# A change to a kernel

A Trainium2 kernel in raw Bass. Each change is traced through the code before it is run; then its result is given, and at the end why.

## The inputs

From the reference program:

~~~python
kernel_name = 'mk_adj_preln_d2_adj_r2_772926'
_drawn_inputs = setup_inputs
def setup_inputs(seed: int=0):
    np.random.seed(seed)
    _w = jnp.asarray
    def _rec_inputs():
        import jax
        import jax.numpy as jnp
        _gk = jax.random.key(seed)
        x = -0.0005207 + 1.001 * jax.random.normal(jax.random.fold_in(_gk, 1), (8192, 128), jnp.float32)
        _a = jax.random.bernoulli(jax.random.fold_in(_gk, 2), 0.000976562, (8192, 8192))
        _a = jnp.logical_or(_a, jnp.swapaxes(_a, -1, -2))
        _a = jnp.logical_or(_a, jnp.eye(8192, dtype=bool))
        _af = _a.astype(jnp.float32)
        adj = _af
        return (x, adj)
    x, adj = _rec_inputs()
    def _L0_gnn_setup():
        import jax, jax.numpy as jnp
        import numpy as np
        N = 4096
        IN_F = 128
        OUT_F = 128
        ATTN_DIM = 2
        NEG_INF = -1e+18
        key = jax.random.key(seed)
        k1, k2, k3, k4, k5 = jax.random.split(key, 5)
        node_feats = jax.random.normal(k1, (N, IN_F), dtype=jnp.float32)
        Ahat = (jax.random.uniform(k2, (N, N)) < 0.01).astype(jnp.float32)
        Ahat = Ahat.at[jnp.arange(N), jnp.arange(N)].set(1.0)
        bound_w = 1.0 / np.sqrt(IN_F)
        bound_wa = 1.0 / np.sqrt(OUT_F)
        bound_a = 1.0 / np.sqrt(2 * ATTN_DIM)
        w = jax.random.uniform(k3, (IN_F, OUT_F), minval=-bound_w, maxval=bound_w, dtype=jnp.float32)
        w_a = jax.random.uniform(k4, (OUT_F, ATTN_DIM), minval=-bound_wa, maxval=bound_wa, dtype=jnp.float32)
        a = jax.random.uniform(k5, (2 * ATTN_DIM, 1), minval=-bound_a, maxval=bound_a, dtype=jnp.float32)
        return {'node_feats': node_feats, 'Ahat': Ahat, 'w': w, 'w_a': w_a, 'a': a}
    _L0_gnn_all = _L0_gnn_setup()
    _L0_gnn_in = {k: v for k, v in _L0_gnn_all.items() if k in ('w', 'w_a', 'a')}
    del _L0_gnn_all
    def _L1_gnn_setup():
        import jax, jax.numpy as jnp
        import numpy as np
        N, F_IN, F_OUT = (4096, 128, 128)
        key = jax.random.key(seed)
        k1, k2, k3, k4 = jax.random.split(key, 4)
        X = jax.random.normal(k1, (N, F_IN), dtype=jnp.float32)
        A = jax.random.uniform(k2, (N, N), dtype=jnp.float32)
        W = jax.random.normal(k3, (F_OUT, F_IN), dtype=jnp.float32) * (1.0 / np.sqrt(F_IN))
        b = jax.random.normal(k4, (F_OUT,), dtype=jnp.float32) * 0.01
        return {'X': X, 'A': A, 'W': W, 'b': b}
    _L1_gnn_all = _L1_gnn_setup()
    _L1_gnn_in = {k: v for k, v in _L1_gnn_all.items() if k in ('W', 'b')}
    del _L1_gnn_all
    return {'x': x, 'adj': adj, 'L0_gnn_w': _L0_gnn_in['w'], 'L0_gnn_w_a': _L0_gnn_in['w_a'], 'L0_gnn_a': _L0_gnn_in['a'], 'L1_gnn_W': _L1_gnn_in['W'], 'L1_gnn_b': _L1_gnn_in['b']}
def setup_inputs(seed=0):
    import zlib
    import numpy as np
    out = dict(_drawn_inputs(seed))
    spreads = {}
    factors = {'L0_gnn_w_a': 8.0, 'L0_gnn_a': 8.0, 'L1_gnn_b': 6.058}
    for name, (base, spread) in spreads.items():
        noise = np.random.default_rng([zlib.crc32(name.encode()), seed]).standard_normal(out[name].shape)
        drawn = base * np.exp(spread * noise) if base else spread * noise
        out[name] = jnp.asarray(drawn.astype(out[name].dtype))
    for name, factor in factors.items():
        out[name] = (out[name] * factor).astype(out[name].dtype)
    return out
~~~

## The kernel

This version passes the check below. Parts that the changes do not touch are left out, as marked.

~~~python
from contextlib import ExitStack
import math
import numpy as np
import concourse.bass as bass
from concourse import mybir
F32, F16, BF16 = mybir.dt.float32, mybir.dt.float16, mybir.dt.bfloat16
U8, U16, U32, I32 = mybir.dt.uint8, mybir.dt.uint16, mybir.dt.uint32, mybir.dt.int32
ALU = mybir.AluOpType
ACT = mybir.ActivationFunctionType
AX = mybir.AxisListType
P = 128
N = 8192
D = 128
T = N // P
BL = 4
SB = T // BL
IW = BL * P
CT = 4
CH = T // CT
OCT = 8
NSTAGE = 4
NMASK = 4
ACT_MASKS = range(3, CH, 2)
EPS = 1e-5
# ... lines 25 to 27 left out
ROUND = float(3 << 22)
TOP = 60
BUCKETS = 3
LOW = TOP - 30 * BUCKETS + 1
M_SCALE = 1024.0
SPREAD = (30 * BUCKETS - 1) * math.log(2.0) - 1.5
NV0 = 2 * D + 2 + BUCKETS
BOUND = 2.0 ** 14 / (math.sqrt(D) * 1.42)
GROUPS = [(0, 1, 0), (1, 1, 0), (2, 1, 1), (3, 1, 1)] + [(2 * p, 2, p) for p in range(2, SB // 2)]
EARLY = [(e + 1) // 2 for e in range(SB - 1)] + [0]
FIRST_L1 = 1
ROW_STEPS = 5
PLACES = {0: [], 1: [13], 2: [-1, 13], 3: [-1, 7, 13], 4: [-1, 3, 7, 13], 5: [-1, 3, 7, 10, 13],
          6: [-1, 2, 4, 7, 10, 13], 7: [-1, 2, 4, 6, 8, 11, 13]}
ROW_PLACES = {
    "act": [dict(evac=0, low=1, sqrt=2, relu=3, store=4, turn=6, high=9),
            dict(evac=2, low=0, sqrt=4, relu=5, store=6, turn=8, high=12)],
    "dve": [dict(low=1, sums=1, stats=2, scales=3, v=9), dict(low=0, sums=2, stats=3, scales=4, v=11)],
    "pe": [dict(turn=5, weigh=7), dict(turn=5, weigh=7)],
}
LATE = 2
def row_parts(engine, octets, c):
    return [k for k, at in ROW_PLACES[engine][octets >= LATE].items() if at == c]
LATE_OCTETS = [(s, o) for s in range(SB) for o in range(EARLY[s], SB // 2)]
def row_order(engine):
    return sorted(ROW_PLACES[engine][0], key=ROW_PLACES[engine][0].get)
def act_masks_through(s, c):
    return len(ACT_MASKS) * s + sum(k <= c for k in ACT_MASKS)
def octets_before(s, first, octets):
    return sum(k // 2 for k in range(first)) + (s - first) * octets
def octets_through_late(s):
    return sum(EARLY) + sum(SB // 2 - o for o in EARLY[:s + 1])
def build(nc, ins, outs):
    adj, x_in, w_in, wT_in, waT_in, a_in, WT_in, b_in = ins
    out = outs
    att_dram = nc.dram_tensor("att_scratch", (P, SB, BL, D), F32, kind="Internal").ap()
    y_dram = nc.dram_tensor("y_scratch", (P, SB, BL, D), F32, kind="Internal").ap()
    ctx = ExitStack()
    def sb(name, shape, dt):
        return ctx.enter_context(nc.sbuf_tensor(name, shape, dt))
    def sem(name):
        return ctx.enter_context(nc.semaphore(name))
    bits = sb("bits", [P, SB, OCT * IW], U8)
    V0 = sb("V0", [P, T, NV0], F16)
    V1 = sb("V1", [P, T, 2 * D], F16)
# ... lines 73 to 75 left out
    unp = sb("unp", [P, 2, 2, OCT * IW // 2], F16)
    ev = sb("ev", [P, BL, NV0], F32)
    num = sb("num", [P, BL, D], F32)
    xb = sb("xb", [P, BL, D], F32)
    yb = sb("yb", [P, BL, D], F32)
    low = sb("low", [P, BL, D], F32)
    ident = sb("ident", [P, P], F32)
    WT = sb("WT", [P, D], F32)
# ... lines 84 to 86 left out
    dall = sb("dall", [P, T], F32)
    sig = sb("sig", [P, 8], F32)
# ... lines 89 to 102 left out
    own = sb("own", [P, BL, D], F32)
    wide_f = sb("wide_f", [P, 1], I32)
    attg = sb("attg", [P, BL, D], F32)
# ... lines 106 to 108 left out
    H = low_half.rearrange("p (t f) -> p t f", f=D)
    X = high_half.rearrange("p (t f) -> p t f", f=D)
    v1f = V1[:, :, :].rearrange("p t f -> p (t f)").bitcast(F32)
    hT = [v1f[:, 512 * k:512 * k + 512] for k in range(2)]
    at = [1024]
    def small(n):
        a = at[0]
        at[0] += n
        return v1f[:, a:a + n]
# ... lines 118 to 154 left out
    ps0 = ctx.enter_context(nc.psum_tensor("ps0", [P, BL, 512], F32))
    ps1 = ctx.enter_context(nc.psum_tensor("ps1", [P, 2, 512], F32))
    psT = ctx.enter_context(nc.psum_tensor("psT", [P, 512], F32))
    psH = ctx.enter_context(nc.psum_tensor("psH", [P, 512], F32))
# ... lines 159 to 175 left out
    mean_cp = sem("mean_cp")
# ... lines 177 to 212 left out
    unpacked = sem("unpacked")
    l1_octet = sem("l1_octet")
# ... lines 215 to 229 left out
    v1_ready = sem("v1_ready")
    l1_low = sem("l1_low")
    l1_scaled = sem("l1_scaled")
    biased = sem("biased")
    own_ready = sem("own_ready")
    own_added = sem("own_added")
# ... lines 236 to 238 left out
    dall_done = sem("dall_done")
    l1_sum = sem("l1_sum")
    y_ready = sem("y_ready")
    y_stored = sem("y_stored")
    tail_x = [sem(f"tail_x{k}") for k in range(2)]
    tail_low = sem("tail_low")
    tail_sum = sem("tail_sum")
    tail_scaled = sem("tail_scaled")
    tail_out = sem("tail_out")
    out_stored = [sem(f"out_stored{k}") for k in range(2)]
    def wait(eng, s, value):
        if not isinstance(value, int) or value > 0:
            eng.wait_ge(s, value)
    def superblocks(eng, body):
        for first, count, octets in GROUPS:
            if count == 1:
                body(first, first, octets)
            else:
                with eng.Fori(first, first + count) as s:
                    body(s, first, octets)
    def wide(v):
        return v.unsqueeze(2).broadcast_to([P, v.shape[1], D])
    def per_block(v):
        return v.unsqueeze(1).broadcast_to([P, BL, D])
    def tail_ps(s):
        return ps0[:, 2 * (s % 2):2 * (s % 2) + 2, :]
    def tail_part(s):
        return ev[:, :, D * (s % 2):D * (s % 2) + D]
    def copy_products(copy, g):
        src = setH[g % 2][:, :, 0:2 * (D + 1)].rearrange("p a (b f) -> p a b f", b=2)
        copy(H[:, 4 * g:4 * g + 4, :].rearrange("p (a b) f -> p a b f", b=2), src[:, :, :, 0:D])
        copy(f[:, 4 * g:4 * g + 4].rearrange("p (a b) -> p a b", b=2), src[:, :, :, D]).then_inc(
            hp_cp if g < 8 else hp_cp2, 1)
# ... lines 272 to 275 left out
    def _(sp):
        for q in range(4):
            sp.dma_start(X[:, 16 * q:16 * q + 16, :],
                         x_in[:, 4 * q:4 * q + 4].rearrange("p s b f -> p (s b) f")).then_inc(x_part[q], 16)
            if q == 0:
                for dst, src in [(wG[:, 0:D], w_in), (wTt, wT_in), (waT[0:2, :], waT_in), (a2[0:2, :], a_in),
                                 (WT[:, :], WT_in), (bias[:, :], b_in)]:
                    sp.dma_start(dst, src).then_inc(weights_in, 16)
        for c in range(NSTAGE):
            sp.dma_start(stage[:, c, :], adj[0, c]).then_inc(adj_landed[c], 16)
        sp.wait_ge(wide_known, 1)
        wide_sp = sp.value_load(wide_f[0:1, 0:1], min_val=0, max_val=1)
        with sp.If(wide_sp > 0):
            with sp.Fori(0, SB) as s:
                for sweep in range(2):
                    with sp.Fori(0, CH) as c:
                        sp.wait_ge(g_free, 2 * CH * s + CH * sweep + c + 1)
                        sp.dma_start(g_adj, adj[s, c]).then_inc(g_landed, 16)
                sp.wait_ge(g_att, s + 1)
                sp.dma_start(att_dram[:, s], attg[:, :, :]).then_inc(g_stored, 16)
            sp.wait_ge(g_stored, 16 * SB + 1)
        def body(s, first, octets):
            for c in range(CH):
                n = CH * s + c
                if not (isinstance(s, int) and n < NSTAGE):
                    wait(sp, mask_ready, n - NSTAGE + 1)
                    wait(sp, byte_ready, n - NSTAGE + 1)
                    sp.dma_start(stage[:, c % NSTAGE, :], adj[s, c]).then_inc(adj_landed[c % NSTAGE], 16)
                if c == 13:
                    wait(sp, biased, s)
                    sp.dma_start(xb[:, :, :], x_in[:, s]).then_inc(x_loaded, 16)
                    with sp.If(wide_sp > 0):
                        wait(sp, att_used, s)
                        sp.dma_start(attg[:, :, :], att_dram[:, s]).then_inc(att_loaded, 16)
        superblocks(sp, body)
        for s in range(SB + 2):
            if s < SB:
                if s == 0:
                    sp.wait_ge(y_stored, 16 * SB)
                    sp.wait_ge(own_ready, SB)
                if s >= 2:
                    sp.wait_ge(out_stored[s % 2], 16 * (s // 2))
                sp.dma_start([xb, num][s % 2][:, :, :], y_dram[:, s]).then_inc(tail_x[s % 2], 16)
            if 1 <= s <= SB:
                sp.wait_ge(tail_out, s)
                sp.dma_start(out[:, s - 1], [xb, num][(s - 1) % 2][:, :, :]).then_inc(out_stored[(s - 1) % 2], 16)
        for k in range(2):
            sp.wait_ge(out_stored[k], 16 * SB // 2)
    @block.gpsimd
    def _(pool):
        nc.gpsimd.memset(ident[:], 0.0).then_inc(pool_consts, 1)
        nc.gpsimd.memset(one[:, :], 1.0)
        pool.wait_ge(pool_consts, 1)
        nc.gpsimd.affine_select(out=ident[:], in_=ident[:], compare_op=ALU.not_equal, fill=1.0, base=0,
                                pattern=[[-1, P]], channel_multiplier=1).then_inc(pool_consts, 1)
        for b in range(BUCKETS):
            nc.gpsimd.memset(cw[:, b:b + 1], 2.0 ** -(TOP - 14 - 30 * b)).then_inc(pool_consts, 1)
        for q in range(4):
            pool.wait_ge(var_done, q + 1)
            nc.gpsimd.tensor_tensor(X[:, 16 * q:16 * q + 16, :], X[:, 16 * q:16 * q + 16, :],
                                    mv[:, 16 * q:16 * q + 16, 0].unsqueeze(2).broadcast_to([P, 16, D]),
                                    ALU.subtract).then_inc(centred, 1)
        pool.wait_ge(kmax_done, 1)
        nc.gpsimd.partition_all_reduce(ext_all, ext, P, bass.bass_isa.ReduceOp.max).then_inc(kall_done, 1)
        for q in range(4):
            pool.wait_ge(v0_hi, q + 1)
            nc.gpsimd.tensor_tensor(V0[:, 16 * q:16 * q + 16, D:2 * D], X[:, 16 * q:16 * q + 16, :],
                                    V0[:, 16 * q:16 * q + 16, 0:D], ALU.subtract).then_inc(v0_lo, 1)
        def rows(s):
            e = s - 1
            if not (isinstance(s, int) and s - 2 < FIRST_L1):
                pool.wait_ge(l1_sum, s - 2)
                nc.gpsimd.tensor_tensor(low[:, :, :], low[:, :, :], wide(dback[:, :]), ALU.mult).then_inc(l1_scaled, 1)
                pool.wait_ge(l1_scaled, s - 2)
                pool.wait_ge(own_added, s - 1)
                nc.gpsimd.tensor_tensor(yb[:, :, :], yb[:, :, :], low[:, :, :], ALU.add).then_inc(y_ready, 1)
            pool.wait_ge(z_ready, e + 1)
            if isinstance(s, int):
                pool.wait_ge(mean_cp, 1)
            nc.gpsimd.tensor_tensor(ev[:, :, 0:D], wide(zero_row[:, :]), per_block(meanh[:, :]),
                                    ALU.mult).then_inc(zrow_done, 1)
            with pool.If(wide_pool > 0):
                pool.wait_ge(att_loaded, 16 * (e + 1))
                pool.wait_ge(row_step, ROW_STEPS * (e + 1))
                nc.gpsimd.tensor_tensor(num[:, :, :], attg[:, :, :],
                                        one[:, :].unsqueeze(2).broadcast_to([P, BL, D]), ALU.mult).then_inc(att_used, 1)
                pool.wait_ge(att_used, e + 1)
            pool.wait_ge(x_loaded, 16 * (e + 1))
            pool.wait_ge(zrow_done, e + 1)
            nc.gpsimd.tensor_tensor(xb[:, :, :], xb[:, :, :], ev[:, :, 0:D], ALU.add).then_inc(xz_ready, 1)
            pool.wait_ge(h_ready, e + 1)
            wait(pool, y_stored, 16 * e)
            nc.gpsimd.tensor_tensor(yb[:, :, :], xb[:, :, :], per_block(bias[:, :]), ALU.add).then_inc(biased, 1)
            pool.wait_ge(v1_hi, e + 1)
            nc.gpsimd.tensor_tensor(V1s[:, e, :, D:2 * D], num[:, :, :], V1s[:, e, :, 0:D],
                                    ALU.subtract).then_inc(v1_ready, 1)
            nc.gpsimd.tensor_tensor(own[:, :, :], num[:, :, :], wide(dself[:, :]), ALU.mult).then_inc(own_ready, 1)
            pool.wait_ge(own_ready, e + 1)
            pool.wait_ge(biased, e + 1)
            nc.gpsimd.tensor_tensor(yb[:, :, :], yb[:, :, :], own[:, :, :], ALU.add).then_inc(own_added, 1)
        pool.wait_ge(wide_known, 1)
        wide_pool = pool.value_load(wide_f[0:1, 0:1], min_val=0, max_val=1)
        rows(1)
        rows(2)
        with pool.Fori(3, SB + 1) as s:
            rows(s)
    @block.scalar
    def _(act):
        act.wait_ge(vec_consts, 2)
        for g in range(16):
            act.wait_ge(tr_done, g + 1)
# ... lines 387 to 398 left out
        def high_parts(q):
            sl = slice(16 * q, 16 * q + 16)
            act.wait_ge(v0_f32, q + 1)
            nc.scalar.activation(V0[:, sl, 0:D], X[:, sl, :], ACT.Copy).then_inc(v0_hi, 1)
        high_parts(0)
        act.wait_ge(wide_known, 1)
# ... lines 405 to 408 left out
        def rows(s, part, before):
            e = s - 1
            if part == "evac":
                act.wait_ge(l0_done, CH * (e + 1))
                wait(act, rowW_done, e)
                nc.scalar.activation(ev[:, :, :], ps0[:, :, 0:NV0], ACT.Copy).then_inc(ev_ready, 1)
            if part == "low" and not (isinstance(s, int) and s - 2 < FIRST_L1):
                act.wait_ge(l1_octet, before)
                wait(act, y_ready, s - 3)
                nc.scalar.activation(low[:, :, :].rearrange("p (a b) f -> p a b f", b=2),
                                     ps1[:, :, :].rearrange("p a (b f) -> p a b f", b=2)[:, :, :, D:2 * D],
                                     ACT.Copy).then_inc(l1_low, 1)
            if part == "sqrt":
                act.wait_ge(sq_ready, e + 1)
                nc.scalar.activation(rs[:, :], sq[:, :], ACT.Sqrt).then_inc(sqrt_done, 1)
            if part == "relu":
                act.wait_ge(rs_ready, e + 1)
                for b in range(BL):
                    last = nc.scalar.activation(num[:, b, :], xb[:, b, :], ACT.Relu, bias=nbias[:, b:b + 1],
                                                scale=rs[:, b:b + 1])
                last.then_inc(h_ready, 1)
            if part == "store" and not (isinstance(s, int) and s < 2):
                if isinstance(s, int) and s == 2:
                    act.wait_ge(own_added, 1)
                else:
                    act.wait_ge(y_ready, s - 2)
                act.dma_start(y_dram[:, s - 2], yb[:, :, :]).then_inc(y_stored, 16)
            if part == "turn":
                act.wait_ge(rowT_done, e + 1)
                nc.scalar.activation(ev[:, :, 0:D], psT[:, :].rearrange("p (b f) -> p b f", b=BL),
                                     ACT.Copy).then_inc(rowT_copied, 1)
            if part == "high":
                act.wait_ge(v_ready, e + 1)
                nc.scalar.activation(V1s[:, e, :, 0:D], num[:, :, :], ACT.Copy).then_inc(v1_hi, 1)
        def body(s, first, octets):
            for c in range(CH):
                n = CH * s + c
                act.wait_ge(adj_landed[c % NSTAGE], 4 * 16 * s + 16 * (c // NSTAGE + 1))
                if c in ACT_MASKS:
                    wait(act, l0_done, n - NMASK + 1)
                    k = CT * c + CT - 1
                    if isinstance(s, int) and s == 0 and c == ACT_MASKS[0]:
                        act.wait_ge(scale_known, 1)
                    nc.scalar.activation(mask[:, c % NMASK, (CT - 1) * IW:CT * IW],
                                         stage[:, c % NSTAGE, (CT - 1) * IW:CT * IW], ACT.Relu,
                                         scale=scale2[:, k:k + 1]).then_inc(act_mask_ready, 1)
                if c < 2:
                    if isinstance(s, int) and s == 0 and c == 0:
                        act.wait_ge(mean_mm, 1)
                        act.wait_ge(v0_f32, 1)
                    dst = bits[:, s, c * CT * IW:(c + 1) * CT * IW]
                else:
                    wait(act, packed, 14 * s + (c - 2) - 1)
                    dst = byte[:, c % 2, :]
                nc.scalar.activation(dst.rearrange("p (a l r) -> p a r l", l=P, r=2),
                                     stage[:, c % NSTAGE, :].rearrange("p (a r l) -> p a r l", l=P, r=2),
                                     ACT.Copy).then_inc(byte_ready, 1)
                if isinstance(s, int) and s == 0 and c in (3, 4, 6):
                    high_parts({3: 1, 4: 2, 6: 3}[c])
                if not (isinstance(s, int) and s == 0):
                    for part in row_parts("act", octets, c):
                        rows(s, part, octets_before(s, first, octets))
        superblocks(act, body)
        for part in row_order("act"):
            rows(SB, part, sum(EARLY))
        act.wait_ge(own_added, SB)
        act.dma_start(y_dram[:, SB - 1], yb[:, :, :]).then_inc(y_stored, 16)
        for s in range(SB):
            act.wait_ge(l1_octet, octets_through_late(s))
            if s >= 2:
                act.wait_ge(tail_out, s - 1)
            nc.scalar.activation(tail_part(s).rearrange("p (a b) f -> p a b f", b=2),
                                 tail_ps(s).rearrange("p a (b f) -> p a b f", b=2)[:, :, :, D:2 * D],
                                 ACT.Copy).then_inc(tail_low, 1)
    @block.tensor
    def _(pe):
        pe.wait_ge(weights_in, 96)
        nc.tensor.matmul(ps1[:, 0, 0:1], waT[0:2, :], a2[0:2, :], start=True, stop=True).then_inc(w_mm, 1)
        pe.wait_ge(g_cp, 1)
        nc.tensor.matmul(ps1[:, 0, 1:2], wTt, wa2, start=True, stop=True).then_inc(w_mm, 1)
        pe.wait_ge(wsq_done, 2)
        pe.wait_ge(vec_consts, 2)
        nc.tensor.matmul(ps1[:, 1, 0:2 * D], ones, wsq, start=True, stop=True).then_inc(w_mm, 1)
        pe.wait_ge(pool_consts, 2)
        pe.wait_ge(g_cp, 2)
# ... lines 494 to 527 left out
                def tile(k, begin, end):
                    pe.wait_ge(g_ready, T * s + k + 1)
                    for b in range(BL):
                        last = nc.tensor.matmul(ps0[:, b, 0:D + 1], g_prob[:, b * P:(b + 1) * P], g_h,
                                                start=begin, stop=end)
                    last.then_inc(g_mm, 1)
# ... lines 534 to 538 left out
        def chunk(s, c):
            n = CH * s + c
            pe.wait_ge(mask_ready, n + 1)
            for t in range(CT):
                k = CT * c + t
                if c in ACT_MASKS and t == CT - 1:
                    pe.wait_ge(act_mask_ready, act_masks_through(s, c))
                for b in range(BL):
                    last = nc.tensor.matmul(ps0[:, b, 0:NV0], mask[:, c % NMASK, t * IW + b * P:t * IW + (b + 1) * P],
                                            V0[:, k, :], start=(k == 0), stop=(k == T - 1))
            last.then_inc(l0_done, 1)
        def octet(sums, count, o, slot, begin, end):
            pe.wait_ge(unpacked, count + 1)
            for t in range(OCT):
                for b in range(BL):
                    last = nc.tensor.matmul(sums[:, b // 2, (b % 2) * 2 * D:(b % 2 + 1) * 2 * D],
                                            unp[:, slot, b % 2, t * 256 + (b // 2) * P:t * 256 + (b // 2 + 1) * P],
                                            V1[:, OCT * o + t, :], start=(begin and t == 0 and b % 2 == 0),
                                            stop=(end and t == OCT - 1), skip_group_check=True)
            return last
        def rows(s, part):
            e = s - 1
            if part == "turn":
                pe.wait_ge(h_ready, e + 1)
                for b in range(BL):
                    last = nc.tensor.transpose(psT[:, b * P:(b + 1) * P], num[:, b, :], ident[:, :])
                last.then_inc(rowT_done, 1)
            if part == "weigh":
                pe.wait_ge(rowT_copied, e + 1)
                wait(pe, v_ready, e)
                for b in range(BL):
                    last = nc.tensor.matmul(psH[:, b * P:(b + 1) * P], ev[:, b, 0:D], WT[:, :],
                                            start=(b == 0), stop=(b == BL - 1), skip_group_check=True)
                last.then_inc(rowW_done, 1)
        def body(s, first, octets):
            for c in range(CH):
                if c == 0:
                    take(s, first, octets, -1)
                    if isinstance(s, int) and s == 0:
                        pe.wait_ge(v0_lo, 1)
                    else:
                        pe.wait_ge(ev_ready, s)
                if isinstance(s, int) and s == 0 and c % 4 == 0 and c:
                    pe.wait_ge(v0_lo, c // 4 + 1)
                chunk(s, c)
                if not (isinstance(s, int) and s == 0):
                    for part in row_parts("pe", octets, c):
                        rows(s, part)
                take(s, first, octets, c)
        def take(s, first, octets, c):
            for o, at in enumerate(PLACES[octets]):
                if at == c:
                    if isinstance(s, int) and s - 2 < FIRST_L1:
                        pe.wait_ge(mean_cp, 1)
                    elif o == 0:
                        pe.wait_ge(l1_sum, s - 2)
                    pe.wait_ge(v1_ready, 2 * o + 2)
                    octet(ps1, octets_before(s, first, octets) + o, o, o % 2, o == 0, o == octets - 1).then_inc(l1_octet, 1)
        superblocks(pe, body)
        for count, (s, o) in enumerate(LATE_OCTETS, sum(EARLY)):
            if o == EARLY[s]:
                wait(pe, tail_sum, s - 1)
                if s == 0:
                    pe.wait_ge(ev_ready, SB)
            if (s, o) == (0, SB // 2 - 1):
                pe.wait_ge(v1_ready, SB)
            octet(tail_ps(s), count, o, count % 2, o == EARLY[s], o == SB // 2 - 1).then_inc(l1_octet, 1)
            for part in {(0, 3): ["turn"], (0, 5): ["weigh"]}.get((s, o), ()):
                rows(SB, part)
    def own_maxima(dve):
        steps = 3 * T + 6
        f_of = f.rearrange("p (c t) -> p c t", t=CT)
        fs_of = fs.rearrange("p (c t) -> p c t", t=CT)
        rstd_of = rstd.rearrange("p (c t) -> p c t", t=CT)
        H_of = H.rearrange("p (c t) f -> p c t f", t=CT)
        def step(ins, n):
            ins.then_inc(g_vec, 1)
            dve.wait_ge(g_vec, n)
        step(nc.vector.tensor_scalar(nf1, ext_all[:, 1:2], 1.0, None, ALU.add), 1)
        nc.vector.tensor_scalar(fs, f, nf1, 0.5, ALU.add, ALU.max).then_inc(g_vec, 1)
        nc.vector.memset(g_max, 0.0).then_inc(g_vec, 1)
        nc.vector.memset(g_h[:, D:D + 1], 1.0).then_inc(g_free, 1)
# ... lines 621 to 671 left out
    def _(dve):
        steps = [0]
        def link(ins):
            steps[0] += 1
            ins.then_inc(vec_step, 1)
            dve.wait_ge(vec_step, steps[0])
        nc.vector.memset(ones, 1.0).then_inc(vec_consts, 1)
        nc.vector.memset(epsc, EPS).then_inc(vec_consts, 1)
        def stats(q):
            dve.wait_ge(x_part[q], 16)
            for t in range(16 * q, 16 * q + 16):
                last = nc.vector.bn_stats(st[:, t, :], X[:, t, :])
            link(last)
            for t in range(16 * q, 16 * q + 16):
                last = nc.vector.bn_aggr(mv[:, t, :], st[:, t, :])
            last.then_inc(var_done, 1)
# ... lines 688 to 728 left out
        def scaled_products(q):
            sl = slice(16 * q, 16 * q + 16)
            nc.vector.tensor_tensor(X[:, sl, :], H[:, sl, :], wide(mS[:, sl]), ALU.mult).then_inc(v0_f32, 1)
# ... lines 732 to 759 left out
        def pack(s, c):
            if c < 2:
                return
            dve.wait_ge(byte_ready, CH * s + c + 1)
            if c >= 4:
                dve.wait_ge(packed, 14 * s + (c - 2) - 1)
            dst = bits[:, s, (c % 2) * CT * IW:(c % 2 + 1) * CT * IW].bitcast(U32)
            nc.vector.scalar_tensor_tensor(dst, byte[:, c % 2, :].bitcast(U32), c // 2, dst,
                                           ALU.logical_shift_left, ALU.bitwise_or).then_inc(packed, 1)
        def unpack(s, o, slot, free):
            wait(dve, l1_octet, free)
            for par in range(2):
                shift = 14 - o - 8 * par
                last = nc.vector.tensor_scalar(
                    unp[:, slot, par, :].bitcast(U32), bits[:, s, :].bitcast(U32), abs(shift), 0x40004000,
                    ALU.logical_shift_left if shift >= 0 else ALU.logical_shift_right, ALU.bitwise_and)
            last.then_inc(unpacked, 1)
        def rows(s, part):
            e = s - 1
            def step(ins, k):
                ins.then_inc(row_step, 1)
                dve.wait_ge(row_step, ROW_STEPS * e + k)
            if part == "sums":
                dve.wait_ge(ev_ready, e + 1)
                wait(dve, own_ready, e)
                nc.vector.tensor_tensor(cprod[:, :, :], ev[:, :, 2 * D + 2:NV0],
                                        cw[:, :].unsqueeze(1).broadcast_to([P, BL, BUCKETS]), ALU.mult)
                step(nc.vector.tensor_tensor(den[:, :], ev[:, :, 2 * D], ev[:, :, 2 * D + 1], ALU.add), 1)
                step(nc.vector.tensor_reduce(cnt[:, :], cprod[:, :, :], AX.X, ALU.add), 2)
                nc.vector.tensor_tensor(num[:, :, :], ev[:, :, 0:D], ev[:, :, D:2 * D], ALU.add)
                step(nc.vector.tensor_scalar(zero_row[:, :], cnt[:, :], 0.0, None, ALU.is_equal), 3)
                nc.vector.scalar_tensor_tensor(den[:, :], den[:, :], sig[:, 2:3], zero_row[:, :], ALU.mult,
                                               ALU.add).then_inc(z_ready, 1)
                dve.wait_ge(z_ready, e + 1)
                step(nc.vector.reciprocal(rden[:, :], den[:, :]), 4)
                step(nc.vector.tensor_tensor(num[:, :, :], num[:, :, :], wide(rden[:, :]), ALU.mult), 5)
            if part == "stats":
                dve.wait_ge(xz_ready, e + 1)
                nc.vector.scalar_tensor_tensor(xb[:, :, :], num[:, :, :], 0.0, xb[:, :, :], ALU.max,
                                               ALU.add).then_inc(x1_ready, 1)
                dve.wait_ge(x1_ready, e + 1)
                for b in range(BL):
                    last = nc.vector.bn_stats(bst[:, b, :], xb[:, b, :])
                last.then_inc(rstat_done, 1)
                dve.wait_ge(rstat_done, 2 * e + 1)
                nc.vector.tensor_scalar(sq[:, BL:2 * BL], cnt[:, :], 1.0, None, ALU.add)
                for b in range(BL):
                    last = nc.vector.bn_aggr(bmv[:, b, :], bst[:, b, :])
                last.then_inc(rstat_done, 1)
                dve.wait_ge(rstat_done, 2 * e + 2)
                nc.vector.tensor_scalar(sq[:, 0:BL], bmv[:, :, 1], EPS, None, ALU.add).then_inc(sq_ready, 1)
            if part == "scales":
                if not (isinstance(s, int) and s - 2 < FIRST_L1):
                    dve.wait_ge(y_ready, s - 2)
                dve.wait_ge(sqrt_done, e + 1)
                nc.vector.reciprocal(rs[:, :], rs[:, :]).then_inc(rs_recip, 1)
                dve.wait_ge(rs_recip, e + 1)
                nc.vector.scalar_tensor_tensor(nbias[:, :], bmv[:, :, 0], -1.0, rs[:, 0:BL], ALU.mult, ALU.mult)
                nc.vector.tensor_copy(dalls[:, e, :], rs[:, BL:2 * BL])
                nc.vector.tensor_scalar(dsig[:, :], rs[:, BL:2 * BL], sig[:, 1:2], None, ALU.mult)
                nc.vector.tensor_scalar(dself[:, :], rs[:, BL:2 * BL], sig[:, 3:4], None, ALU.mult)
                nc.vector.tensor_scalar(dback[:, :], rs[:, BL:2 * BL], sig[:, 4:5], None,
                                        ALU.mult).then_inc(rs_ready, 1)
            if part == "low" and not (isinstance(s, int) and s - 2 < FIRST_L1):
                dve.wait_ge(l1_low, s - 2)
                part4 = low[:, :, :].rearrange("p (a b) f -> p a b f", b=2)
                nc.vector.tensor_tensor(part4, ps1[:, :, :].rearrange("p a (b f) -> p a b f", b=2)[:, :, :, 0:D],
                                        part4, ALU.add).then_inc(l1_sum, 1)
            if part == "v":
                dve.wait_ge(rowW_done, e + 1)
                dve.wait_ge(rs_ready, e + 1)
                nc.vector.tensor_tensor(num[:, :, :], psH[:, :].rearrange("p (b f) -> p b f", b=BL),
                                        wide(dsig[:, :]), ALU.mult).then_inc(v_ready, 1)
        def body(s, first, octets):
            place = {}
            for o, at in enumerate(PLACES[octets]):
                place[at + 1 if at in place else at] = o
            def take(c):
                if c in place:
                    o = place[c]
                    if o == 0:
                        dve.wait_ge(packed, 14 * s)
                    unpack(s - 1, o, o % 2, octets_before(s, first, octets) + (o - 1 if o >= 2 else 0))
            take(-1)
            for c in range(CH):
                n = CH * s + c
                dve.wait_ge(adj_landed[c % NSTAGE], 4 * 16 * s + 16 * (c // NSTAGE + 1))
                wait(dve, l0_done, n - NMASK + 1)
                for t in range(CT - (c in ACT_MASKS)):
                    k = CT * c + t
                    last = nc.vector.tensor_scalar(mask[:, c % NMASK, t * IW:(t + 1) * IW],
                                                   stage[:, c % NSTAGE, t * IW:(t + 1) * IW], 0.0,
                                                   scale2[:, k:k + 1], ALU.is_gt, ALU.mult)
                last.then_inc(mask_ready, 1)
                if isinstance(s, int) and s == 0:
                    if c == 2:
                        count_columns()
                    if c in (2, 3, 6):
                        scaled_products({2: 1, 3: 2, 6: 3}[c])
                    if c == 3:
                        dve.wait_ge(mean_mm, 2)
                        nc.vector.tensor_scalar(meanh[:, :], ps1[:, 0, 128:256], 1.0 / N, 0.0, ALU.mult,
                                                ALU.max).then_inc(mean_cp, 1)
                pack(s, c)
                if not (isinstance(s, int) and s == 0):
                    for part in row_parts("dve", octets, c):
                        rows(s, part)
                take(c)
        superblocks(dve, body)
        def finish(s):
            ybuf = [xb, num][s % 2]
            part = tail_part(s)
            part4 = part.rearrange("p (a b) f -> p a b f", b=2)
            dve.wait_ge(tail_low, s + 1)
            nc.vector.tensor_tensor(part4, tail_ps(s).rearrange("p a (b f) -> p a b f", b=2)[:, :, :, 0:D], part4,
                                    ALU.add).then_inc(tail_sum, 1)
            dve.wait_ge(tail_sum, s + 1)
            dve.wait_ge(dall_done, 1)
            nc.vector.tensor_tensor(part, part, wide(dalls[:, s, :]), ALU.mult).then_inc(tail_scaled, 1)
            dve.wait_ge(tail_scaled, s + 1)
            dve.wait_ge(tail_x[s % 2], 16 * (s // 2 + 1))
            nc.vector.tensor_tensor(ybuf[:, :, :], ybuf[:, :, :], part, ALU.add).then_inc(tail_out, 1)
        dve.wait_ge(packed, 14 * SB)
        for count, (s, o) in enumerate(LATE_OCTETS, sum(EARLY)):
            unpack(s, o, count % 2, max(sum(EARLY), count - 1))
            if s == 0:
                for part in {1: ["low", "sums"], 2: ["stats"], 3: ["scales"], 6: ["v"]}.get(o, ()):
                    rows(SB, part)
            if count > sum(EARLY):
                before, first = LATE_OCTETS[count - sum(EARLY) - 1]
                if before >= 1 and first == EARLY[before]:
                    if before == 1:
                        nc.vector.tensor_scalar(dall[:, :], dall[:, :], sig[:, 4:5], None,
                                                ALU.mult).then_inc(dall_done, 1)
                    finish(before - 1)
        finish(SB - 1)
    ctx.close()
_INS = [("adj", (SB, CH, P, CT * IW)), ("x", (P, SB, BL, D)), ("w", (D, D)), ("wT", (D, D)), ("waT", (2, D)),
        ("a", (2, 1)), ("WT", (D, D)), ("b", (P, D))]
def kernel(x, adj, L0_gnn_w, L0_gnn_w_a, L0_gnn_a, L1_gnn_W, L1_gnn_b):
    import concourse.bacc as bacc
# ... lines 901 to 914 left out
    ins = [nc.dram_tensor(f"{name}_in", shape, F32, kind="ExternalInput").ap() for name, shape in _INS]
    out = nc.dram_tensor("out", (P, SB, BL, D), F32, kind="ExternalOutput").ap()
# ... lines 917 to 921 left out
~~~

## The check

Each version is built for the chip and then run in the instruction-level simulator with its race detector on. The run must end, and the outputs must be finite and agree with the reference within bounds. A version can fail by a data race, a semaphore race, a deadlock, NaN or inf, wrong values, a read of memory that it has not written, or a refusal by the build. The simulator fills memory that was never written with NaN and refuses most reads of bytes that still belong to an earlier tile.

## Change 1, to the kernel above

~~~diff
--- before.py
+++ after.py
@@ -33,12 +33,25 @@
 SPREAD = (30 * BUCKETS - 1) * math.log(2.0) - 1.5
 NV0 = 2 * D + 2 + BUCKETS
 BOUND = 2.0 ** 14 / (math.sqrt(D) * 1.42)
-GROUPS = [(0, 1, 0), (1, 1, 0), (2, 1, 1), (3, 1, 1)] + [(2 * p, 2, p) for p in range(2, SB // 2)]
-EARLY = [(e + 1) // 2 for e in range(SB - 1)] + [0]
-FIRST_L1 = 1
+FIRST_L1 = 2
+GROUPS = [(0, 1, 0), (1, 1, 0), (2, 1, 0), (3, 1, 1)] + [(2 * p, 2, p) for p in range(2, SB // 2)]
+PLACES = {0: [], 1: [13], 2: [-1, 13], 3: [-1, 6, 13], 4: [-1, 3, 7, 13], 5: [-1, 3, 7, 10, 13],
+          6: [-1, 2, 4, 7, 10, 13], 7: [-1, 2, 4, 6, 8, 11, 13]}
+BACKLOG = {3: (6, [(8, 0), (10, 1)]), 4: (5, [(10, 2)])}
+BACKLOG_ROWS = [0, 1, 3, 4]
+FIRST_BACKLOG = 6
 ROW_STEPS = 5
-PLACES = {0: [], 1: [13], 2: [-1, 13], 3: [-1, 7, 13], 4: [-1, 3, 7, 13], 5: [-1, 3, 7, 10, 13],
-          6: [-1, 2, 4, 7, 10, 13], 7: [-1, 2, 4, 6, 8, 11, 13]}
+def sequence(octets):
+    back, extra = BACKLOG.get(octets, (0, []))
+    return sorted([(at, 0, o) for o, at in enumerate(PLACES[octets])] + [(at, back, o) for at, o in extra])
+def taken_by(e):
+    taken = []
+    for first, count, octets in GROUPS:
+        for s in range(first, first + count):
+            for _, back, o in sequence(octets):
+                if (s - back if back else s - 1) == e:
+                    taken.append(o)
+    return taken
 ROW_PLACES = {
     "act": [dict(evac=0, low=1, sqrt=2, relu=3, store=4, turn=6, high=9),
             dict(evac=2, low=0, sqrt=4, relu=5, store=6, turn=8, high=12)],
@@ -48,20 +61,29 @@
 LATE = 2
 def row_parts(engine, octets, c):
     return [k for k, at in ROW_PLACES[engine][octets >= LATE].items() if at == c]
-LATE_OCTETS = [(s, o) for s in range(SB) for o in range(EARLY[s], SB // 2)]
+LATE_OF = [[o for o in range(SB // 2) if o not in taken_by(s)] for s in range(SB)]
+LATE_OCTETS = [(s, o) for s in range(SB) for o in LATE_OF[s]]
+_n = len(LATE_OF[0])
+LATE_OCTETS[_n - 1:_n + 2] = [LATE_OCTETS[_n], LATE_OCTETS[_n + 1], LATE_OCTETS[_n - 1]]
+LAST_OF = [LATE_OCTETS.index((s, LATE_OF[s][-1])) for s in range(SB)]
+EARLY_OCTETS = SB * SB // 2 - len(LATE_OCTETS)
 def row_order(engine):
     return sorted(ROW_PLACES[engine][0], key=ROW_PLACES[engine][0].get)
 def act_masks_through(s, c):
     return len(ACT_MASKS) * s + sum(k <= c for k in ACT_MASKS)
 def octets_before(s, first, octets):
-    return sum(k // 2 for k in range(first)) + (s - first) * octets
+    before = sum(count * len(sequence(k)) for start, count, k in GROUPS if start < first)
+    return before + (s - first) * len(sequence(octets))
+def shares(s):
+    return s - 1 - FIRST_L1
 def octets_through_late(s):
-    return sum(EARLY) + sum(SB // 2 - o for o in EARLY[:s + 1])
+    return EARLY_OCTETS + LAST_OF[s] + 1
 def build(nc, ins, outs):
     adj, x_in, w_in, wT_in, waT_in, a_in, WT_in, b_in = ins
     out = outs
     att_dram = nc.dram_tensor("att_scratch", (P, SB, BL, D), F32, kind="Internal").ap()
     y_dram = nc.dram_tensor("y_scratch", (P, SB, BL, D), F32, kind="Internal").ap()
+    backlog_dram = nc.dram_tensor("backlog_scratch", (P, len(BACKLOG_ROWS), BL, D), F32, kind="Internal").ap()
     ctx = ExitStack()
     def sb(name, shape, dt):
         return ctx.enter_context(nc.sbuf_tensor(name, shape, dt))
@@ -242,6 +264,10 @@
     y_stored = sem("y_stored")
     tail_x = [sem(f"tail_x{k}") for k in range(2)]
     tail_low = sem("tail_low")
+    backlog_copied = sem("backlog_copied")
+    backlog_stored = sem("backlog_stored")
+    backlog_loaded = sem("backlog_loaded")
+    backlog_added = sem("backlog_added")
     tail_sum = sem("tail_sum")
     tail_scaled = sem("tail_scaled")
     tail_out = sem("tail_out")
@@ -262,6 +288,7 @@
         return v.unsqueeze(1).broadcast_to([P, BL, D])
     def tail_ps(s):
         return ps0[:, 2 * (s % 2):2 * (s % 2) + 2, :]
+    backlog_buffers = [low, yb, own, attg]
     def tail_part(s):
         return ev[:, :, D * (s % 2):D * (s % 2) + D]
     def copy_products(copy, g):
@@ -309,6 +336,9 @@
                         sp.dma_start(attg[:, :, :], att_dram[:, s]).then_inc(att_loaded, 16)
         superblocks(sp, body)
         for s in range(SB + 2):
+            if s == 1:
+                for k, buffer in enumerate(backlog_buffers):
+                    sp.dma_start(buffer[:, :, :], backlog_dram[:, k]).then_inc(backlog_loaded, 16)
             if s < SB:
                 if s == 0:
                     sp.wait_ge(y_stored, 16 * SB)
@@ -344,9 +374,9 @@
         def rows(s):
             e = s - 1
             if not (isinstance(s, int) and s - 2 < FIRST_L1):
-                pool.wait_ge(l1_sum, s - 2)
+                pool.wait_ge(l1_sum, shares(s))
                 nc.gpsimd.tensor_tensor(low[:, :, :], low[:, :, :], wide(dback[:, :]), ALU.mult).then_inc(l1_scaled, 1)
-                pool.wait_ge(l1_scaled, s - 2)
+                pool.wait_ge(l1_scaled, shares(s))
                 pool.wait_ge(own_added, s - 1)
                 nc.gpsimd.tensor_tensor(yb[:, :, :], yb[:, :, :], low[:, :, :], ALU.add).then_inc(y_ready, 1)
             pool.wait_ge(z_ready, e + 1)
@@ -377,7 +407,8 @@
         wide_pool = pool.value_load(wide_f[0:1, 0:1], min_val=0, max_val=1)
         rows(1)
         rows(2)
-        with pool.Fori(3, SB + 1) as s:
+        rows(3)
+        with pool.Fori(4, SB + 1) as s:
             rows(s)
     @block.scalar
     def _(act):
@@ -414,7 +445,7 @@
                 nc.scalar.activation(ev[:, :, :], ps0[:, :, 0:NV0], ACT.Copy).then_inc(ev_ready, 1)
             if part == "low" and not (isinstance(s, int) and s - 2 < FIRST_L1):
                 act.wait_ge(l1_octet, before)
-                wait(act, y_ready, s - 3)
+                wait(act, y_ready, shares(s) - 1)
                 nc.scalar.activation(low[:, :, :].rearrange("p (a b) f -> p a b f", b=2),
                                      ps1[:, :, :].rearrange("p a (b f) -> p a b f", b=2)[:, :, :, D:2 * D],
                                      ACT.Copy).then_inc(l1_low, 1)
@@ -428,10 +459,10 @@
                                                 scale=rs[:, b:b + 1])
                 last.then_inc(h_ready, 1)
             if part == "store" and not (isinstance(s, int) and s < 2):
-                if isinstance(s, int) and s == 2:
-                    act.wait_ge(own_added, 1)
+                if isinstance(s, int) and s - 2 < FIRST_L1:
+                    act.wait_ge(own_added, s - 1)
                 else:
-                    act.wait_ge(y_ready, s - 2)
+                    act.wait_ge(y_ready, shares(s))
                 act.dma_start(y_dram[:, s - 2], yb[:, :, :]).then_inc(y_stored, 16)
             if part == "turn":
                 act.wait_ge(rowT_done, e + 1)
@@ -440,9 +471,18 @@
             if part == "high":
                 act.wait_ge(v_ready, e + 1)
                 nc.scalar.activation(V1s[:, e, :, 0:D], num[:, :, :], ACT.Copy).then_inc(v1_hi, 1)
+        def backlog(s, taken):
+            act.wait_ge(l1_octet, taken)
+            act.wait_ge(y_ready, shares(s))
+            nc.scalar.activation(low[:, :, :], psT[:, :].rearrange("p (b f) -> p b f", b=BL),
+                                 ACT.Copy).then_inc(backlog_copied, 1)
+            act.wait_ge(backlog_copied, s - FIRST_BACKLOG + 1)
+            act.dma_start(backlog_dram[:, s - FIRST_BACKLOG], low[:, :, :]).then_inc(backlog_stored, 16)
         def body(s, first, octets):
             for c in range(CH):
                 n = CH * s + c
+                if octets in BACKLOG and c == 15:
+                    act.wait_ge(backlog_stored, 16 * (s - FIRST_BACKLOG + 1))
                 act.wait_ge(adj_landed[c % NSTAGE], 4 * 16 * s + 16 * (c // NSTAGE + 1))
                 if c in ACT_MASKS:
                     wait(act, l0_done, n - NMASK + 1)
@@ -468,9 +508,11 @@
                 if not (isinstance(s, int) and s == 0):
                     for part in row_parts("act", octets, c):
                         rows(s, part, octets_before(s, first, octets))
+                if octets in BACKLOG and c == 13:
+                    backlog(s, octets_before(s, first, octets) + len(sequence(octets)) - 1)
         superblocks(act, body)
         for part in row_order("act"):
-            rows(SB, part, sum(EARLY))
+            rows(SB, part, EARLY_OCTETS)
         act.wait_ge(own_added, SB)
         act.dma_start(y_dram[:, SB - 1], yb[:, :, :]).then_inc(y_stored, 16)
         for s in range(SB):
@@ -556,6 +598,17 @@
                                             V1[:, OCT * o + t, :], start=(begin and t == 0 and b % 2 == 0),
                                             stop=(end and t == OCT - 1), skip_group_check=True)
             return last
+        def backlog_octet(count, o, slot, begin, end):
+            pe.wait_ge(unpacked, count + 1)
+            for t in range(OCT):
+                for b in range(BL):
+                    for part in range(2):
+                        last = nc.tensor.matmul(psT[:, b * P:(b + 1) * P],
+                                                unp[:, slot, b % 2, t * 256 + (b // 2) * P:t * 256 + (b // 2 + 1) * P],
+                                                V1[:, OCT * o + t, part * D:(part + 1) * D],
+                                                start=(begin and t == 0 and b == 0 and part == 0),
+                                                stop=(end and t == OCT - 1), skip_group_check=True)
+            return last
         def rows(s, part):
             e = s - 1
             if part == "turn":
@@ -586,24 +639,31 @@
                         rows(s, part)
                 take(s, first, octets, c)
         def take(s, first, octets, c):
-            for o, at in enumerate(PLACES[octets]):
-                if at == c:
-                    if isinstance(s, int) and s - 2 < FIRST_L1:
-                        pe.wait_ge(mean_cp, 1)
-                    elif o == 0:
-                        pe.wait_ge(l1_sum, s - 2)
-                    pe.wait_ge(v1_ready, 2 * o + 2)
-                    octet(ps1, octets_before(s, first, octets) + o, o, o % 2, o == 0, o == octets - 1).then_inc(l1_octet, 1)
+            before = octets_before(s, first, octets)
+            for q, (at, back, o) in enumerate(sequence(octets)):
+                if at != c:
+                    continue
+                pe.wait_ge(v1_ready, 2 * o + 2)
+                if back:
+                    last = backlog_octet(before + q, o, q % 2, o == BACKLOG[octets][1][0][1],
+                                         o == BACKLOG[octets][1][-1][1])
+                    last.then_inc(l1_octet, 1)
+                    continue
+                if isinstance(s, int) and s - 2 < FIRST_L1:
+                    pe.wait_ge(mean_cp, 1)
+                elif o == 0:
+                    pe.wait_ge(l1_sum, shares(s))
+                octet(ps1, before + q, o, q % 2, o == 0, o == octets - 1).then_inc(l1_octet, 1)
         superblocks(pe, body)
-        for count, (s, o) in enumerate(LATE_OCTETS, sum(EARLY)):
-            if o == EARLY[s]:
+        for count, (s, o) in enumerate(LATE_OCTETS, EARLY_OCTETS):
+            if o == LATE_OF[s][0]:
                 wait(pe, tail_sum, s - 1)
                 if s == 0:
                     pe.wait_ge(ev_ready, SB)
-            if (s, o) == (0, SB // 2 - 1):
+            if (s, o) == LATE_OCTETS[LAST_OF[0]]:
                 pe.wait_ge(v1_ready, SB)
-            octet(tail_ps(s), count, o, count % 2, o == EARLY[s], o == SB // 2 - 1).then_inc(l1_octet, 1)
-            for part in {(0, 3): ["turn"], (0, 5): ["weigh"]}.get((s, o), ()):
+            octet(tail_ps(s), count, o, count % 2, o == LATE_OF[s][0], o == LATE_OF[s][-1]).then_inc(l1_octet, 1)
+            for part in {3: ["turn"], 5: ["weigh"]}.get(count - EARLY_OCTETS, ()):
                 rows(SB, part)
     def own_maxima(dve):
         steps = 3 * T + 6
@@ -810,7 +870,7 @@
                 nc.vector.tensor_scalar(sq[:, 0:BL], bmv[:, :, 1], EPS, None, ALU.add).then_inc(sq_ready, 1)
             if part == "scales":
                 if not (isinstance(s, int) and s - 2 < FIRST_L1):
-                    dve.wait_ge(y_ready, s - 2)
+                    dve.wait_ge(y_ready, shares(s))
                 dve.wait_ge(sqrt_done, e + 1)
                 nc.vector.reciprocal(rs[:, :], rs[:, :]).then_inc(rs_recip, 1)
                 dve.wait_ge(rs_recip, e + 1)
@@ -821,7 +881,7 @@
                 nc.vector.tensor_scalar(dback[:, :], rs[:, BL:2 * BL], sig[:, 4:5], None,
                                         ALU.mult).then_inc(rs_ready, 1)
             if part == "low" and not (isinstance(s, int) and s - 2 < FIRST_L1):
-                dve.wait_ge(l1_low, s - 2)
+                dve.wait_ge(l1_low, shares(s))
                 part4 = low[:, :, :].rearrange("p (a b) f -> p a b f", b=2)
                 nc.vector.tensor_tensor(part4, ps1[:, :, :].rearrange("p a (b f) -> p a b f", b=2)[:, :, :, 0:D],
                                         part4, ALU.add).then_inc(l1_sum, 1)
@@ -831,15 +891,14 @@
                 nc.vector.tensor_tensor(num[:, :, :], psH[:, :].rearrange("p (b f) -> p b f", b=BL),
                                         wide(dsig[:, :]), ALU.mult).then_inc(v_ready, 1)
         def body(s, first, octets):
-            place = {}
-            for o, at in enumerate(PLACES[octets]):
-                place[at + 1 if at in place else at] = o
+            place = {at: q for q, (at, _, _) in enumerate(sequence(octets))}
             def take(c):
                 if c in place:
-                    o = place[c]
-                    if o == 0:
+                    q = place[c]
+                    _, back, o = sequence(octets)[q]
+                    if q == 0:
                         dve.wait_ge(packed, 14 * s)
-                    unpack(s - 1, o, o % 2, octets_before(s, first, octets) + (o - 1 if o >= 2 else 0))
+                    unpack(s - (back or 1), o, q % 2, octets_before(s, first, octets) + max(q - 1, 0))
             take(-1)
             for c in range(CH):
                 n = CH * s + c
@@ -874,24 +933,29 @@
             nc.vector.tensor_tensor(part4, tail_ps(s).rearrange("p a (b f) -> p a b f", b=2)[:, :, :, 0:D], part4,
                                     ALU.add).then_inc(tail_sum, 1)
             dve.wait_ge(tail_sum, s + 1)
+            if s in BACKLOG_ROWS:
+                k = BACKLOG_ROWS.index(s)
+                if k == 0:
+                    dve.wait_ge(backlog_loaded, 16 * len(BACKLOG_ROWS))
+                nc.vector.tensor_tensor(part, part, backlog_buffers[k][:, :, :], ALU.add).then_inc(backlog_added, 1)
+                dve.wait_ge(backlog_added, k + 1)
             dve.wait_ge(dall_done, 1)
             nc.vector.tensor_tensor(part, part, wide(dalls[:, s, :]), ALU.mult).then_inc(tail_scaled, 1)
             dve.wait_ge(tail_scaled, s + 1)
             dve.wait_ge(tail_x[s % 2], 16 * (s // 2 + 1))
             nc.vector.tensor_tensor(ybuf[:, :, :], ybuf[:, :, :], part, ALU.add).then_inc(tail_out, 1)
         dve.wait_ge(packed, 14 * SB)
-        for count, (s, o) in enumerate(LATE_OCTETS, sum(EARLY)):
-            unpack(s, o, count % 2, max(sum(EARLY), count - 1))
-            if s == 0:
-                for part in {1: ["low", "sums"], 2: ["stats"], 3: ["scales"], 6: ["v"]}.get(o, ()):
-                    rows(SB, part)
-            if count > sum(EARLY):
-                before, first = LATE_OCTETS[count - sum(EARLY) - 1]
-                if before >= 1 and first == EARLY[before]:
-                    if before == 1:
-                        nc.vector.tensor_scalar(dall[:, :], dall[:, :], sig[:, 4:5], None,
-                                                ALU.mult).then_inc(dall_done, 1)
-                    finish(before - 1)
+        for count, (s, o) in enumerate(LATE_OCTETS, EARLY_OCTETS):
+            unpack(s, o, count % 2, max(EARLY_OCTETS, count - 1))
+            k = count - EARLY_OCTETS
+            for part in {1: ["low", "sums"], 2: ["stats"], 3: ["scales"], 6: ["v"]}.get(k, ()):
+                rows(SB, part)
+            if k - 2 in LAST_OF:
+                before = LAST_OF.index(k - 2)
+                if before == 0:
+                    nc.vector.tensor_scalar(dall[:, :], dall[:, :], sig[:, 4:5], None, ALU.mult).then_inc(dall_done, 1)
+                finish(before)
+        finish(SB - 2)
         finish(SB - 1)
     ctx.close()
 _INS = [("adj", (SB, CH, P, CT * IW)), ("x", (P, SB, BL, D)), ("w", (D, D)), ("wT", (D, D)), ("waT", (2, D)),
~~~

### Trace

1. The diff, hunk by hunk.
 - Constants: FIRST_L1 becomes 2, GROUPS gives s=2 no octets, PLACES[3] becomes [-1,6,13], and BACKLOG, sequence, taken_by, LATE_OF, a reordered LATE_OCTETS, LAST_OF and shares are added.
 - DRAM backlog_scratch [P,4,BL,D], four semaphores, backlog_buffers = low, yb, own, attg.
 - SP loads four buffers at tail s==1. Pool peels rows(3) and uses shares.
 - ACT: shares, backlog() at c==13, a backlog_stored wait at c==15.
 - PE: backlog_octet into psT, take by sequence, the tail by LATE_OF.
 - DVE: place by sequence, an add in finish, finish moved by LAST_OF.

2. Groups and octets. SB=16. GROUPS: 0,1,2 with 0; 3 with 1; (4,5) with 2; (6,7) with 3; (8,9) with 4; (10,11) with 5; (12,13) with 6; (14,15) with 7.
 sequence(3): (-1,0,0),(6,0,1),(8,6,0),(10,6,1),(13,0,2), five items. sequence(4): (-1,0),(3,1),(7,2),(10,back 5,o=2),(13,3), five items.
 Backlog rows: s=6→0, 7→1, 8→3, 9→4. BACKLOG_ROWS=[0,1,3,4] matches index s-6.
 Taken normally: row e=s-1. e=2: [0]; e=3,4: 0,1; e=5,6: 0..2; e=7,8: 0..3; e=9,10: 0..4; e=11,12: 0..5; e=13,14: 0..6. Backlog: rows 0,1: {0,1}; row 3 adds o=2; row 4 adds o=2.

3. LATE_OF. Row 0: 2..7 (6); row 1: 2..7 (6); row 2: 1..7 (7); row 3: 3..7 (5); row 4: 3..7 (5); rows 5,6: 5 each; rows 7,8: 4; 9,10: 3; 11,12: 2; 13,14: 1; row 15: 8. Sum 6+6+7+5+5+10+8+6+4+2+8=67.
 Early: 1+4+10+10+10+12+14=61, and 128-67=61, so EARLY_OCTETS agrees. `octets_before` sums to the same.
 _n=6: slots 5..7 become (1,2),(1,3),(0,7). LAST_OF[0]=7, LAST_OF[1]=11, LAST_OF[2]=18, then 23, 28, 33, 38, 42, 46, 49, 52, 54, 56, 57, 58, 66.

4. Does V1 availability hold for backlog? At s=6, o=0,1 need v1_ready 2 and 4. At s=8, o=2 needs 6. At s=4, c=13, o=1 needs rows 2 and 3 in V1: v1_ready 4, from e=3 computed in s=4: "v" at 11, "high" at 12, then Pool. That fits. For s=6, o=2 needs v1_ready 6 (e=5, produced in s=6) at c=13. s=3: o=0 needs 2, ready in s=2.

5. unp slots: unpack count q uses slot q%2 and free = before+max(q-1,0). For q=0, free=before: all previous octets done. For q=1, free=before, so slot 1's last user (before-1 or earlier) is done. For q=2, free is before+1: the q=0 user is done. This closes. In the tail, max(61,count-1) covers slot reuse: count's slot was used by count-2, complete at l1_octet≥count-1. At count 61 and 62 the wait is 61, all early octets. Good.
 Order of unpacked counts: PE waits before+q+1 and DVE issues in sequence order. DVE's take(6) falls after its chunk 6, and PE's take after chunk 6. Both orders agree.

6. psT as the backlog accumulator: "turn" at s=6 (octets 3≥LATE) is PE c=5, transposes to psT; ACT "turn" reads psT at c=8 by ACT's order, but the backlog octet is on PE at c=8. PE at c=7 runs "weigh", which does `pe.wait_ge(rowT_copied, e + 1)`. Therefore the psT copy is complete before PE's c=8 octet. For s=8 the octet is at c=10, after weigh. Next turn into psT, at s=7 c=5: PE waits `h_ready, e+1`. That is incremented by ACT's relu in s=7 c=5, after ACT's c=15 wait on backlog_stored for s=6, which follows the psT copy. Ordered. For s=10, the turn follows likewise.

7. psT group flags: `start=(begin and t == 0 and b == 0 and part == 0)` is on the first matmul in the bank, the others find clear bits and overwrite, then part 1 accumulates. All outputs span 128 partitions, with disjoint 128-column ranges in one bank. The second octet at s=6 has begin False because o=1≠0. At s=8, o=2 is both begin and end. part 0 plus part 1 adds the high and low halves. No skip_group_check appears to be missing? Diff lines show `stop=(end and t == OCT - 1), skip_group_check=True)`. Present. Between octets of s=6, at c=9, nothing writes psT.

8. ACT backlog reads psT after `l1_octet, taken`, with taken = before+5-1. For s=6: before=5; items q=0..3 complete at 9, and the wait is 9. q=3 is the last backlog octet. For s=8: the same. The fifth octet, at c=13 on PE, goes to ps1, a different bank. Does ACT's c=13 wait deadlock? PE's octet at c=10 needs masks of chunk 10 and unpacked from DVE after c=10; neither needs ACT beyond c=13. ACT's wait `y_ready, shares(s)`: s=6 → 3, which Pool produces in rows(6) for row s-2=4.

9. y_ready count: rows(4) is the first increment (s-2=2, not <2), so rows(s) brings s-3=shares(s). Agrees. low use: ACT "low" at s (c=0) fills low after y_ready ≥ shares(s)-1; DVE adds, Pool scales and adds to yb. After y_ready shares(s), low is free, so the backlog overwrite is safe. The next low write at s+1 c=0 comes after the backlog_stored wait at c=15 of s. At s=6 c=15: 16; s=9: 64. The DMA reads low after backlog_copied s-5. Good.

10. Pool rows(s) y_ready waits l1_sum shares, then `own_added, s - 1`. Is rows(s) on Pool waiting on anything of ACT after c=13? It adds low to yb before z_ready, and needs dback from row e-1: DVE's "scales" for e overwrites dback after waiting y_ready shares(s). Fine. ACT's store uses y_ready shares(s) and for s=2,3 own_added s-1: own_added 1 and 2. For rows(4) y is row 2; rows 0,1 have no early share normally, matching. xb at y: yb wait `y_stored, 16 * e` unchanged.

11. PE `l1_sum, shares(s)` at o==0: s=3 is an int with s-2=1<2, so mean_cp. s=4: shares 1 requires the l1_sum from DVE "low" in s=4 (octets 2, place c=0), while PE takes octet o=0 at c=-1 of s=4. The DVE low at s=4, c=0 reads ps1 from s=3's octet; ACT "low" at c=0 waits l1_octet, before=1. DVE c=0 runs chunk 0's masks and then low; its take(-1) only unpacks count 1, with free=1, the s=3 octet, done without PE's s=4 work. PE waits before chunk 0; ACT c=0 masks none of chunk 0. DVE's chunk 0 needs l0_done of earlier chunks. No cycle. ev_ready ordering: s=4 has evac at ACT c=2 but PE chunk 0 waits ev_ready s. ACT c=2 needs adj_landed for chunk 2 and packed up to 14s-1; stage depth 4 gives chunk 2 before PE. Masks 0..3 need l0_done of s-1 only. This closes.

12. SP tail: at s==1 the loads of low, yb, own, attg come after s==0's waits y_stored 256 and own_ready 16.
 - Are they free? y_stored 256 needs ACT's final store of yb, after own_added 16, thus own and yb are done. low: y_ready for row 14 precedes own_added 16 in Pool order; rows(16)'s y_ready increments before "store" at SB, which waited it and feeds y_stored. Good.
 - attg: read by Pool in rows under wide_pool only, before own_added. The load of attg for row 15 precedes att_used. In the narrow path nobody touches attg.
 - backlog_dram reads: are the stores complete? Every 16 stores are waited by ACT at c==15 through backlog_stored, up to 64, before ACT's last y store, whose y_stored SP waits. Ordered across. DRAM rows are disjoint.
 Does SP's s==0 y_stored wait deadlock? It needs rows(SB) in the tail, and DVE finish(0) needs tail_x, but finish(0) is issued at k=9.

13. DVE tail: rows parts at k=1,2,3,6; `count` runs before finish. PE turn at k=3 and weigh at k=5. DVE "v" at k=6 requires rowW_done 16, by weigh after PE's octet k=5. Octet k=5 is now (1,2), first of row 1, with `wait(pe, tail_sum, s - 1)`=0, skipped. It writes tail_ps(1)=ps0 banks 2,3, free after ev_ready 16, waited at s==0. DVE unpack k=6 waits l1_octet 61+5=66: octets k 0..4. Fine. Final v1_ready SB=16 waited at k=7, (0,7), which needs Pool after v. Octets before it with o=7: none. Row 1's o=7 is at k=11. Good.
 The stats k=2 etc. use ps1 "low" with ACT's EARLY_OCTETS=61: good.

14. tail_ps reuse: row 2's first at k=12 waits tail_sum 1, finish(0) at DVE k=9. Row 3 first waits tail_sum 2, finish(1) at k=13. Row 3 starts at k=19. finish(2) at k=20; row 4 starts k=24, waits 3. For short rows: rows 13 (k=57), 14 (58), 15 (59). Row 14 waits tail_sum 13 = finish(12), with LAST_OF 56, so finish(12) at DVE k=58, after unpack k=58, which waits l1_octet 61+57: octets k≤56. Octet 58 on PE then waits for tail_sum 13. No cycle. Row 15 at k=59 waits 14 = finish(13) at k=59, after its unpack waiting octets ≤57. Good. finish(14): 58+2=60, in LAST_OF → finish(14) is called at k=60.

15. After the loop come `finish(SB - 2)` and `finish(SB - 1)`. Is finish(14) called twice? k reaches 66, so k=60 satisfies k-2=58=LAST_OF[14]. Recount: rows 0+1 end at 11, row 2 (7) 18, 3: 23, 4: 28, 5: 33, 6: 38, 7: 42, 8: 46, 9: 49, 10: 52, 11: 54, 12: 56, 13: 57, 14: 58, and 15 is 8 octets, since taken_by(15) needs s=16, hence 59..66. 16. That call is a duplicate, and its effects follow from the counters.
 - The first finish(14) brings tail_out to 15. SP meets `tail_out, s` with s=15 and starts the DMA that reads xb into out[14].
 - The second finish(14) writes xb with `ybuf + part`. Its waits are tail_low 15, tail_sum 15, dall_done 1, tail_scaled 15 and tail_x[0] 128, all already met. None waits on out_stored[0]. Nothing orders that write against the DMA's read.
 - The second call also raises tail_out to 16, which SP takes as row 15 finished, so it reads num for out[15] while finish(15) has yet to write it.
 - finish(15)'s `tail_sum, s + 1` is 16, already met by the duplicate, so its own sum is not waited for.

17. Forecast. The riskiest backlog accesses (psT reuse, low reuse, the four tail loads) close on rowT_copied, backlog_stored and y_stored. The duplicated finish(14) happens on every schedule and leaves DVE writes of xb and num unordered with output DMAs. Wrong rows 14 and 15 would follow, but the unordered accesses are expected to be reported first.

Verdict before the run: it fails with a data race (chance of passing: 4 in 100).

### Result

The version failed with a data race.

~~~text
RaceCondition: Single-core race (core 0)
READ(ev) without proper synchronization with prior op WRITE(ev) which is DVE instruction #2067, but this READ is only synchronized with DVE instructions through #2062.
Prior Instruction I-13692 : DVE TensorTensor wait:S[tail_low]>=15 out=[dt.float32@ev_set:[[1044, 128], [261, 4], [1, 128]]] in=[dt.float32@ps0_set:[[2048, 128], [256, 4], [1, 128]], dt.float32@ev_set:[[1044, 128], [261, 4], [1, 128]]] op=AluOpType.add  update:S[tail_sum]++1
Current Instruction I-13695 : DVE TensorTensor wait:S[dall_done]>=1 out=[dt.float32@ev_set:[[1044, 128], [261, 4], [1, 128]]] in=[dt.float32@ev_set:[[1044, 128], [261, 4], [1, 128]], dt.float32@dall_set+56:[[64, 128], [1, 4], [0, 128]]] op=AluOpType.mult  update:S[tail_scaled]++1
~~~

## Trying a fix

Step 16 found the fault: `finish(SB - 2)` repeats `finish(14)`. In the message, `dall_set+56` is row 14, and `tail_low` >= 15 is already met. Its DVE `ev` write #2067 raises `tail_sum` to 16, so a wait for 15 covers only #2062. The loop's call must be the only one.

~~~diff
--- before.py
+++ after.py
@@ -956,5 +956,4 @@
                     nc.vector.tensor_scalar(dall[:, :], dall[:, :], sig[:, 4:5], None, ALU.mult).then_inc(dall_done, 1)
                 finish(before)
-        finish(SB - 2)
         finish(SB - 1)
     ctx.close()
~~~

With the duplicate gone, `LAST_OF` gives one call for each of rows 0 to 14 and the last line gives row 15, so `tail_sum`, `tail_scaled` and `tail_out` each end at 16. The loop reaches k = 60, so row 14 is not lost. The remaining risk is a fault that this race hid, most likely in the left-out lines that touch `attg`, or in the four tail loads. The printed semaphore chains for `psT` and `low` close. Chance of passing: 85 in 100.

The patched version passed the check.

The run confirms that removing the repeated call clears the race and that nothing else in this check fails; the patched version was not run on a chip. It cures the fault and gives up no part of the change. Two corrections: "a wait for 15 covers only #2062" is false, since that wait covers the first call's add; #2062 is likely an unpack known through `l1_octet`. "The loop's call must be the only one" is too strict: skipping row 14 in the loop would do too.

## Why change 1 failed

By the race message, this same-engine DVE read needed synchronization, a wait or an explicit drain, that covers the write. Before the change each `finish(s)` ran once, so s + 1 counted its own add. Harm on a chip is inferred: the Trainium skill's Vector engine page says the DRAIN does not make a same-engine read-after-write safe, but its stale tail was measured with a copy of the tail alone, while this multiply reads from the head.

The trace in hindsight. The trace's forecast was right. Steps 14 to 16 decided it: the call after the loop is a duplicate whose waits are "all already met". The trace then stressed `xb` against the output DMA and finish(15)'s stale `tail_sum`; the reported pair is earlier, inside the duplicate itself. The later pairs were not reached in the failing run, and the patched version, without the duplicate, has neither.

One slip, step 13: "The stats k=2 etc. use ps1". It is `low`, at k=1, that reads `ps1`; `stats` reads no PSUM. Another, step 12: "Every 16 stores" is wrong, since there are four stores, each raising `backlog_stored` by 16 and each waited for at c=15.

The patched version keeps the backlog through `psT` and `low`, so the simulator settles those doubts for itself, not for a chip.

To carry over. When a loop makes its calls under a computed condition and a call is added after it, list which indices the loop already serves: a repeated call that waits on an absolute count such as s + 1 finds it already met and no longer orders its own writes.
